# A change to a kernel

A Trainium2 kernel in raw Bass. Each change is traced through the code before it is run; then its result is given, and at the end why.

## The inputs

From the reference program:

~~~python
kernel_name = 'mk_seq_preln_d2_jaxref_r8_4c7b14'
~~~

The reference program's inputs, by name, type and shape:

~~~text
L0_attn_z: float32 [4, 1024, 128]
L0_attn_W_qkv: float32 [384, 128]
L0_ffn_w_gate: float32 [352, 128]
L0_ffn_w_up: float32 [352, 128]
L0_ffn_w_down: float32 [128, 352]
L1_attn_w_qkv: float32 [384, 128]
L1_attn_w_out: float32 [128, 128]
L1_attn_b_out: float32 [128]
L1_ffn_router_w: float32 [128, 8]
L1_ffn_w1: float32 [8, 128, 512]
L1_ffn_w2: float32 [8, 512, 128]
L1_ffn_bias: float32 [1, 1, 128]
~~~

## The kernel

This version passes the check below. Parts that the changes do not touch are left out, as marked.

~~~python
from contextlib import ExitStack
import numpy as np
import concourse.bass as bass
from concourse import mybir
F32 = mybir.dt.float32
BF16 = mybir.dt.bfloat16
I32 = mybir.dt.int32
U32 = mybir.dt.uint32
ALU = mybir.AluOpType
ACT = mybir.ActivationFunctionType
AX = mybir.AxisListType
B, N, D = 4, 1024, 128
H, DH = 16, 8
P = 128
# ... lines 15 to 17 left out
CH = 512
NCH = TOK // CH
TC = CH // P
HG = 4
G = B * H // HG
# ... lines 23 to 27 left out
SCALE = float(DH) ** -0.5
# ... lines 29 to 49 left out
        self.engine, self.sem, self.n = engine, sem, 0
# ... lines 51 to 71 left out
class FfnWeights:
    def __init__(self, p, c):
        nc = p.nc
        def sb(name, shape):
            return c.enter_context(nc.sbuf_tensor(name, shape, F32))
# ... lines 77 to 115 left out
class Projection:
    RING, STORES = 3, 4
    def __init__(self, p, c, sb, sem, stacks, fw, rows, arena, area, banks):
# ... lines 119 to 126 left out
        self.part = [area[:, self.RING * CH + i * PART:self.RING * CH + (i + 1) * PART].bitcast(BF16).rearrange(
            "p (j n) -> p j n", j=PARTS) for i in range(self.STORES - 1)] + [fw.spare]
# ... lines 129 to 136 left out
        self.s_st = [sem(f"parts_stored{i}") for i in range(self.STORES)]
        self.U = 2 * NCH
# ... lines 139 to 144 left out
    def wait_stored(self, engine):
        for i in range(self.STORES):
            engine.wait_ge(self.s_st[i], 16 * len(range(i, self.U, self.STORES)))
# ... lines 148 to 189 left out
    def scalar(self, act):
# ... lines 191 to 211 left out
        def first_part(u):
            if u >= self.STORES:
                act.wait_ge(self.s_st[u % self.STORES], 16 * (u // self.STORES))
            act.wait_ge(self.s_q, u + 1)
            act.activation(self.part[u % self.STORES][:, 0, :], self.psQ[u % 2][:, :], ACT.Copy).then_inc(self.s_p0, 1)
        def second_part(u):
            act.wait_ge(self.s_rest, u + 1)
            act.activation(self.part[u % self.STORES][:, 1, :], self.rest[:, u % self.RING, :], ACT.Copy).then_inc(self.s_p1, 1)
# ... lines 220 to 235 left out
    def vector(self, dve, between):
# ... lines 237 to 250 left out
        def take_rest(u):
# ... lines 252 to 254 left out
            dve.tensor_tensor(self.rest[:, u % self.RING, :], self.psQ[u % 2][:, :], self.part[u % self.STORES][:, 0, :],
# ... lines 256 to 271 left out
    def gpsimd(self, pool):
# ... lines 273 to 276 left out
        made = Chain(pool, s_made)
        made.link(pool.memset(p.ident[:, :], 0.0))
        ch.inc(pool.affine_select(out=p.ident[:, :], in_=p.ident[:, :], compare_op=ALU.not_equal, fill=1.0,
                                  base=0, pattern=[[-1, P]], channel_multiplier=1))
        made.inc(pool.memset(p.identb[:, :], 0.0))
        made.link(pool.memset(p.maskb[:, :], MASKED))
# ... lines 283 to 287 left out
        for u in range(self.U):
            pool.wait_ge(self.s_p1, u + 1)
            pool.tensor_tensor(self.part[u % self.STORES][:, 2, :], self.rest[:, u % self.RING, :],
                               self.part[u % self.STORES][:, 1, :], ALU.subtract).then_inc(self.s_p2, 1)
# ... lines 292 to 295 left out
    def sync(self, sp, x, w_qkv, w_gate, w_up, w_down):
# ... lines 297 to 305 left out
        for u in range(self.U):
# ... lines 307 to 317 left out
            sp.dma_start((p.qs, p.ks)[k][:, b * D:(b + 1) * D, at:at + CH].rearrange("j p n -> p j n"),
                         self.part[u % self.STORES][:, :, :]).then_inc(self.s_st[u % self.STORES], 16)
# ... lines 320 to 419 left out
def inverse_deviation(dve, ch, p, ts, mv, ve, rstd, tmp):
# ... lines 421 to 423 left out
    ch.link(dve.tensor_scalar(ve[:, :], mv[:, :, 1], EPS, None, ALU.add))
    ch.link(dve.tensor_scalar(rstd[:, :].bitcast(I32), ve[:, :].bitcast(I32), -0.5, RSQRT_BITS, ALU.mult, ALU.add))
    ch.link(dve.tensor_scalar(ve[:, :], ve[:, :], -0.5, None, ALU.mult))
    for _ in range(3):
        ch.link(dve.tensor_tensor(tmp[:, :], rstd[:, :], rstd[:, :], ALU.mult))
        ch.link(dve.tensor_tensor(tmp[:, :], tmp[:, :], ve[:, :], ALU.mult))
        ch.link(dve.scalar_tensor_tensor(rstd[:, :], tmp[:, :], 1.5, rstd[:, :], ALU.add, ALU.mult))
def softmax_phase(p, stacks, rotary, fw, xn, x, w_qkv, w_gate, w_up, w_down, s_zm, s_zs):
# ... lines 432 to 436 left out
    RING = 3
# ... lines 438 to 447 left out
    def pair_behind(g, slot):
        ahead = slot - (PAIRS // 2 - LEAD)
        g, m = (g, PAIRS + ahead) if ahead < 0 else (g + 1, ahead)
        return (g, m) if g < G else None
    order = [("pair", 0, m) for m in range(PAIRS // 2 + 1)] + [("turn", 0, 0)]
    order += [("pair", 0, m) for m in range(PAIRS // 2 + 1, PAIRS // 2 + LEAD)]
    for g in range(G):
        for slot in range(2 * HALVES):
# ... lines 456 to 459 left out
            if slot == 2 * TURN_AT[0] and g + 1 < G:
# ... lines 461 to 463 left out
    order.append(("merge", G - 1, 0))
    use = {x: n for n, x in enumerate(order)}
    with ExitStack() as c:
        def sb(name, shape, dt=F32):
            return c.enter_context(nc.sbuf_tensor(name, shape, dt))
        def sem(name):
            return c.enter_context(nc.semaphore(name))
# ... lines 471 to 480 left out
        psS = [c.enter_context(nc.psum_tensor(f"psS{i}", [P, CH], F32)) for i in range(RING)]
# ... lines 482 to 484 left out
        s_s, s_e = sem("scores_made"), sem("exps_done")
# ... lines 486 to 494 left out
        project = Projection(p, c, sb, sem, stacks, fw, xn, arena, area,
                             [psS[0][:, :], psS[1][:, :], psS[2][:, :], psO[:, :]])
        project.s_made = sem("constants_made")
        block = c.enter_context(nc.Block())
        LAST, spare = (G - 1) * UNITS + (TURN_AT[1] + 1) * HG, psM[use["merge", G - 1, 0] % 2]
        last_banks = [psS[(LAST + i) % RING][:, :] for i in range(RING)] + [spare[:, i, :] for i in range(2)]
        def score_bank(u):
            return psS[u % RING][:, :] if u < LAST else last_banks[(u - LAST) % len(last_banks)]
# ... lines 503 to 512 left out
        def _(pe):
# ... lines 514 to 537 left out
            def two_scores(g, half, i):
                cq, j = half // TB, half % TB
                u0 = (g * HALVES + half) * HG + i
                for part, (q, k) in enumerate(((tq[g % 3], tk[g % 3]), (xq[g % 2], xk[g % 2]))):
                    for n in range(2):
                        u, h = u0 + n, HEADS[i + n]
                        if part == 0:
                            before = last_user(u)
                            if before is None and u >= RING:
                                pe.wait_ge(s_r, use["turn", G - 1, 1] + 1)
                            elif before is not None:
                                pe.wait_ge(s_e, before + 1)
# ... lines 550 to 554 left out
                        if part == 1:
                            ins.then_inc(s_s, 1)
            def av(g, half, part):
                n = g * HALVES + half
                cq, j = half // TB, half % TB
                if part == 0:
# ... lines 561 to 564 left out
                    pe.wait_ge(s_e, (n + 1) * HG)
# ... lines 566 to 574 left out
            def exp_group(g):
                pe.wait_ge(stacks.s_lr[g % 2], stacks.REST_LOAD * (g // 2 + 1))
                for half in range(HALVES):
                    if half == TURN_AT[1]:
                        max_turn(g, 1)
                    if half == TURN_AT[0] and g + 1 < G:
# ... lines 581 to 614 left out
            for g in range(G):
                exp_group(g)
            for part in range(2):
                av(G - 1, HALVES - 1, part)
            merge_turn(G - 1)
        @block.scalar
        def _(act):
# ... lines 622 to 627 left out
            for g in range(G):
                for half in range(HALVES):
# ... lines 630 to 632 left out
                    for i, h in enumerate(HEADS):
                        u = n * HG + i
                        act.wait_ge(s_s, u + 1)
                        act.activation(pr[n % SLOTS_P][:, h, :], score_bank(u), ACT.Exp,
                                       scale=SCALE).then_inc(s_e, 1)
# ... lines 638 to 645 left out
            keep(G - 1, 1)
        @block.vector
        def _(dve):
# ... lines 649 to 668 left out
            def merge(g):
# ... lines 670 to 683 left out
                dve.tensor_tensor(xs, xs, y[:, :, :].rearrange("p (t h) d -> p t (h d)", t=TB), ALU.add).then_inc(s_mg, 1)
# ... lines 685 to 707 left out
            for kind, g, m in order[PAIRS // 2:]:
                if kind == "pair":
                    reduce_pair(g, m)
                elif kind == "turn":
                    shift_parts(g, m)
                    if g == G - 1 and m:
# ... lines 714 to 719 left out
        def _(pool):
# ... lines 721 to 742 left out
            for g in range(2, G + 1):
                shift_parts(g - 1, 0)
                if g < G:
                    pool.wait_ge(s_av, (g - 1) * HALVES)
                    stacks.fill(pool, g % 2, g)
                    for i in range((g - 2) * FILLS // (G - 2), (g - 1) * FILLS // (G - 2)):
# ... lines 749 to 752 left out
        def _(sp):
# ... lines 754 to 759 left out
            for g in range(G):
                store_shift(g, 0)
                if g:
                    sp.wait_ge(s_s, g * UNITS)
                else:
                    stacks.load_tops(sp, 1)
                if g + 1 < G:
                    stacks.load_rests(sp, g + 1)
                if g + 2 < G:
# ... lines 769 to 779 left out
NDEN = HG * TB
QUAD_ORDER = [("wide", 0), ("lone", 0), ("wide", 1), ("wide", 2), ("wide", 3), ("lone", 1)]
def causal_order():
    d = DENS_FIRST
    seq = [("den", x % HG, x // HG) for x in range(d)]
    for i, num in enumerate(NUMS):
        seq.append(num)
        upto = DENS_FIRST + (i + 1) * (NDEN - DENS_FIRST) // len(NUMS)
        seq += [("den", x % HG, x // HG) for x in range(d, upto)]
        d = upto
    return seq
def causal_sums(seq):
    at, free = {}, 0
    for i, num in enumerate(NUMS):
        kind, n, h = num
        if kind == "wide" and h < HG - 1:
            continue
        free = max(free, seq.index(num) + 3)
# ... lines 798 to 810 left out
def round_fp4(dve, ch, v, amax, rs, magic):
    ch.link(round_scales(dve, ch, v, amax, rs, magic))
    ch.link(dve.tensor_tensor(v, v, magic, ALU.add))
# ... lines 814 to 818 left out
def paced(tasks, banks, kept, patient=()):
# ... lines 820 to 822 left out
    while left:
# ... lines 824 to 839 left out
        _, begin, at, t = best
        label, kind, cost, needs, first = t
# ... lines 842 to 846 left out
        if kind in ("slot", "vector"):
            vector = end
        if kind == "slot":
            bank[bank.index(min(bank))] = end + 0.5
# ... lines 851 to 908 left out
    return [(("bias", n), "vector", 1.3, [("apply", n, "p", 0), ("apply", n, "p", 1)], 0.0)]
def sent_tasks(b, c):
    if 2 * b + c < 3:
        return []
    earlier, half = divmod(2 * b + c - 3, 2)
    return [("send", earlier, 1, half * TC + TC - 1)]
def choice_tasks(b, first):
    tasks = []
    for c in range(2):
        tasks.append((("fy", b, c), "slot", 0.7, [("m", b * HG + HG - 1, c), ("fo", b, c - 1)], first))
        tasks.append((("fo", b, c), "slot", 0.7, [("fy", b, c), ("bias", b)], first))
        tasks.append((("stats_out", b, c), "vector", 1.2, [("fo", b, c)], first))
    share = 1.0 if b < B - 1 else 0.6
    earlier = ("ps", b - 1)
    for cs in [(0, 1)] if b < B - 1 else [(0,), (1,)]:
        of = (b,) if b < B - 1 else (b,) + cs
        norm = ("norm", b, "r") + of[1:]
        tasks.append((norm, "vector", 3.8 * share, [("stats_out", b, c) for c in cs] + [earlier], first))
        for c in cs:
            tasks.append((("apply", b, "r", c), "vector", 1.4, [norm] + sent_tasks(b, c), first))
        for c in cs:
            tasks.append((("rt", b, c), "slot", 0.7, [("apply", b, "r", c), ("l", b, c - 1)], first))
            tasks.append((("l", b, c), "slot", 0.2, [("rt", b, c)], first))
        tasks.append((("top",) + of, "vector", 0.5, [("l", b, c) for c in cs], first))
        tasks.append((("choice_exp",) + of, "other", 2.5, [("top",) + of], first))
        tasks.append((("choose",) + of, "vector", 8.0 * share, [("choice_exp",) + of], first))
        for c in cs:
            tasks.append((("base", b, c), "vector", 0.7, [("apply", b, "r", c), ("base", b, c - 1)], first))
        earlier = ("ps",) + of
        tasks.append((earlier, "slot", 3.0, [("choose",) + of], first))
        last = [earlier] + [("base", b, c) for c in cs]
        for k, i in [(k, i) for c in cs for k in range(2 if b < B - 1 else 1) for i in range(c * TC, (c + 1) * TC)]:
            tasks.append((("send", b, k, i), "other", 2.2 if b < B - 1 else 0.2, last, first))
            last = [("send", b, k, i)]
    return tasks
def sent_half(send, b, c):
    return send[:, (2 * b + c) % 3, :, :]
def send_row(p, pool, send, slots, b, k, i, s_sent):
    pool.indirect_dma_start(p.taken[:, :], bass.IndirectOffsetOnAxis(ap=slots[:, k, b * TB + i:b * TB + i + 1], axis=0),
                            sent_half(send, b, i // TC)[:, i % TC, :], None, bounds_check=SLOTS - 1, oob_is_err=False).then_inc(s_sent[k][b % 2], 16)
def late_phase(p, fw, xn, stacks, send, slots, experts, s_sent, s_out, rotary, w_qkv, w_out, b_out, router, out_bias, out):
    nc = p.nc
    seq = causal_order()
    sums = causal_sums(seq)
    U = len(seq)
    place = {s: i for i, s in enumerate(seq)}
# ... lines 955 to 961 stand in the diff
    merge_at = max(after) - U + 2.0
    tasks, patient = [], set()
    for b in range(B):
        if b:
            tasks += middle_tasks(b, U)
        tasks += bias_task(b)
        for g in range(b * HG, min((b + 1) * HG, G - 1)):
            tasks += merge_tasks(g, (g + 1) * U + merge_at)
        if b < B - 1:
            choice = choice_tasks(b, (b + 1) * HG * U + merge_at)
            tasks += choice
            patient |= {t[0] for t in choice if t[0][0] not in ("fy", "fo")}
    first_half = (G - 1) * U + 2.0 + max(place["den", HG - 1, TC - 1], *[u for u, cq in after.items() if cq == 0])
    last = merge_tasks(G - 1, first_half, (0,)) + choice_tasks(B - 1, first_half)
    early = [t for t in last if (t[0][3] < TC if t[0][0] == "send" else t[0][-1] == 0)]
    body = paced(tasks + early, 1, kept, patient)
    plans = [paced(middle_tasks(0, U), 7, []), [x for x in body if x[0] < G * U - 4.0]]
    given = {x for _, x in plans[1]}
    rest = [t for t in tasks + last + merge_tasks(G - 1, 0.0, (1,)) if t[0] not in given]
    plans.append(paced([t[:4] + (0.0,) for t in rest], 7, []))
    SLOT_KINDS = ("wq", "x", "g", "u", "h", "d", "px", "a", "s", "v", "m", "fy", "fo", "rt", "l", "ps")
    use, bank_of, earlier = {}, [], []
    for i, plan in enumerate(plans):
        n0 = len(bank_of)
        for _, label in plan:
            if label[0] in SLOT_KINDS:
                k = len(bank_of)
                use[label] = k
                ring = 1 if i == 1 else 7
                bank_of.append((k - n0) % ring)
                earlier.append(max((x for x in range(k) if bank_of[x] == bank_of[k]), default=None))
    LEAD_SLOTS = sum(1 for _, x in plans[0] if x[0] in SLOT_KINDS)
    by_act, kept_at, counts = set(), {}, {"dve": 0, "act": 0}
    for label, k in use.items():
        act_keeps = label[1] == 0 and label[0] in ("x", "h", "px", "wq")
        if act_keeps:
            by_act.add(label)
        engine = "act" if act_keeps else "dve"
        counts[engine] += 1
        kept_at[label] = (engine, counts[engine])
    slot_label = list(use)
    lead_kept = {e: max(kept_at[x][1] for x in slot_label[:LEAD_SLOTS] if kept_at[x][0] == e) for e in ("act", "dve")}
    rows_at, units, hq_at = {}, [], {}
    for plan in plans:
        for _, label in plan:
            if label[0] == "round_x":
                rows_at["x", label[1], label[2]] = len(rows_at) + 1
            if label[0] == "apply" and label[2] != "f":
                rows_at["px" if label[2] == "p" else "rt", label[1], label[3]] = len(rows_at) + 1
            if label[0] in ("a", "s"):
                units.append(label)
            if label[0] == "round_h" and (label[1] or label[2] >= SHARED):
                hq_at[label[1:]] = len(hq_at) + 1
    unit_at = {x: i for i, x in enumerate(units)}
    base_at = {x: i for i, x in enumerate([label[1:] for plan in plans for _, label in plan if label[0] == "base"])}
    choice_at = {x: i + 1 for i, x in enumerate([label[1:] for plan in plans for _, label in plan if label[0] == "choose"])}
    with ExitStack() as c:
        def sb(name, shape, dt=F32):
            return c.enter_context(nc.sbuf_tensor(name, shape, dt))
        def sem(name):
# ... lines 1022 to 1028 stand in the diff
        area, magic = fw.area, sb("l_magic", [P, 2 * I])
        gate = area[:, :].rearrange("p (t i) -> p t i", i=I)
        amax, rs = sb("l_amax", [P, 2 * I // QB]), sb("l_rs", [P, 2 * I // QB])
        ht_area = sb("l_ht", [P, HTS * 3 * P])
        ht = ht_area[:, :].rearrange("p (t c d) -> p t c d", t=HTS, c=3)
        wg, wd = sb("l_wg", [P, 2, I]), sb("l_wd", [P, 3, D])
        tab = sb("l_tab", [P, 2, N])
        rot, rot2 = area[:, 0:CH], area[:, CH:2 * CH]
        rest = area[:, 2 * CH:4 * CH].rearrange("p (b n) -> p b n", b=2)
        PART = PARTS * CH // 2
        part = [x.bitcast(BF16).rearrange("p (j n) -> p j n", j=PARTS) for x in (
            area[:, 4 * CH:4 * CH + PART], ht_area[:, 0:PART], ht_area[:, PART:2 * PART])]
        w = sb("l_w", [P, 5, D])
        y, yt, rt = sb("l_y", [P, TB, D]), sb("l_yt", [P, CH]), sb("l_rt", [P, CH])
        wo, bias, rw = sb("l_wo", [P, D]), sb("l_bias", [P, D]), sb("l_router", [P, E])
        bias2 = sb("l_out_bias", [P, D])
        means, stds = [sb(f"l_mv{i}", [P, TB, 2]) for i in range(2)], [sb(f"l_rstd{i}", [P, TB]) for i in range(2)]
        l_ve, l_tmp = sb("l_ve", [P, TB]), sb("l_tmp", [P, TB])
        rd = sb("l_rden", [P, NDEN])
        tri, ones = sb("r_tri", [P, P]), sb("r_ones", [P, P])
        ids_i, ids = sb("r_ids_i", [P, E], I32), sb("r_ids", [P, E])
        top, total = sb("r_top", [P, TB]), sb("r_total", [P, TB])
        lg, e = sb("r_logits", [P, TB, E]), sb("r_ex", [P, TB, E])
        best, which = sb("r_best", [P, TB, 8]), sb("r_which", [P, TB, 8], U32)
        whichf = sb("r_whichf", [P, 2, TB])
        hot, before = sb("r_hot", [P, 2, TB, E]), sb("r_before", [P, 2, TB, E])
        taken, pos, full = sb("r_taken", [P, 2, E]), sb("r_pos", [P, 2, TB]), sb("r_full", [P, 2, TB])
        psS = [c.enter_context(nc.psum_tensor(f"cpsS{i}", [P, 2, CH], F32)) for i in range(3)]
        psO = c.enter_context(nc.psum_tensor("cpsO", [P, CH], F32))
        psB = c.enter_context(nc.psum_tensor("cpsB", [P, CH], F32))
        banks = [psB[:, :]] + [psS[i][:, j, :] for i in range(3) for j in range(2)]
        raw = y[:, 0:4, :]
        s_f, s_kd, s_ka = sem("banks_filled"), sem("banks_kept_by_dve"), sem("banks_kept_by_act")
        s_d, s_rows, s_si, s_hq = sem("dve_steps"), sem("rows_ready"), sem("gates_made"), sem("hidden_quantised")
        s_bl, s_bt = sem("gates_blended"), sem("first_gates_bent")
        s_hs, s_hp = sem("hidden_scaled"), sem("first_hidden_steps")
        s_y, s_p1, s_p2 = sem("quotients_ready"), sem("part1_made"), sem("part2_made")
        s_p0, s_rest = sem("part0_made"), sem("rests_made")
        s_st = [sem(f"parts_stored{i}") for i in range(STORES)]
        s_vk, s_sub, s_ex = sem("values_kept"), sem("logits_shifted"), sem("choice_exps_done")
        s_hot, s_slot, s_c, s_who = sem("choices_made"), sem("slots_made"), sem("constants_made"), sem("token_numbers_made")
        s_w, s_tab, s_wt, s_wk = sem("weights_loaded"), sem("tables_loaded"), sem("weights_turned"), sem("weights_kept")
        s_s, s_e = sem("cscores_made"), sem("cexps_done")
        s_av, s_ev, s_oz = sem("chunks_summed"), sem("csums_kept"), sem("psO_cleared")
        s_base = sem("base_made")
        block = c.enter_context(nc.Block())
# ... lines 1075 to 1104 left out
        def _(pe):
# ... lines 1106 to 1116 left out
            def scores(g, u):
                n = g * U + u
                kind, x, y_ = seq[u]
                if n >= 3:
                    pe.wait_ge(s_e, n - 2)
                if u in (0, DENS_FIRST):
                    pe.wait_ge(s_ld[u > 0][g % 2], LOAD * (g // 2 + 1))
                to = psS[n % 3]
                if kind == "den":
                    q, k = stacks.stacks[0][g % 2], stacks.stacks[1][g % 2]
                    for kh in range(2):
                        ins = pe.matmul(to[:, kh, :], q[:, x, y_ * P:(y_ + 1) * P], k[:, x, kh * CH:(kh + 1) * CH],
                                        start=True, stop=True)
                elif kind == "wide":
                    cq, halves = WIDE[x]
                    for half, pieces in enumerate(halves):
                        for j, col in pieces:
                            a = first_column(cq, j)
                            ins = part_of(g, cq, j, y_, to[:, half, col:col + CH - a])
# ... lines 1136 to 1139 left out
                ins.then_inc(s_s, 1)
            def chunk_sum(g, kind, x, chunk):
# ... lines 1142 to 1147 left out
                pe.wait_ge(s_e, g * U + last + 1)
# ... lines 1149 to 1152 left out
                for j, col in parts:
                    a = first_column(cq, j)
                    for h in range(HG):
                        rhs = pr[QUAD_ORDER.index((kind, x)) % 2][:, h, chunk, col:col + CH - a]
# ... lines 1157 to 1168 left out
            def fill(label):
# ... lines 1170 to 1176 left out
                if kind == "d_head":
                    begun.add(whole)
# ... lines 1179 to 1191 left out
                elif kind in ("g", "u"):
# ... lines 1193 to 1196 left out
                    ins = pe.matmul(to[:, 0:I], xt[:, t * P:(t + 1) * P], wg[:, "gu".index(kind), :], start=True, stop=True)
# ... lines 1198 to 1266 left out
            for g in range(G):
# ... lines 1268 to 1277 left out
            for u in sorted(sums):
                if u >= U:
                    chunk_sum(G - 1, *sums[u])
            pe.wait_ge(s_e, G * U)
# ... lines 1282 to 1284 left out
        def _(act):
# ... lines 1286 to 1307 left out
            def part0(label):
                u = unit_at[label]
                act.wait_ge(s_f, use[label] + 1)
                if u >= STORES:
                    act.wait_ge(s_st[u % STORES], 16 * (u // STORES))
                act.activation(part[u % STORES][:, 0, :], bank(label), ACT.Copy).then_inc(s_p0, 1)
            def work(label):
                kind, n = label[:2]
                if kind == "bend":
                    wait_kept(act, ("g", n, TB - 1))
                    if label[2]:
                        act.wait_ge(s_bl, blends(n, 0))
                    act.activation(bent, gate[:, label[2] * TC:(label[2] + 1) * TC, :], ACT.Tanh, scale=0.5).then_inc(s_si, 1)
                elif kind == "g" and n == 0:
                    if label[2] == 0:
                        keep_down()
                    act.wait_ge(s_f, use[label] + 1)
                    act.activation(first_bent(label[2]), bank(label)[:, 0:I], ACT.Tanh, scale=0.5).then_inc(s_bt, 1)
                elif kind in ("a", "s") and n == 0:
                    u = unit_at[label]
                    if u == 0:
                        part0(units[0])
                    if kind == "a":
                        act.wait_ge(s_kd, kept_at[label][1])
                    else:
                        if u + 1 < 8:
                            part0(units[u + 1])
                        act.wait_ge(s_rest, u // 2 + 1)
                    act.activation(part[u % STORES][:, 1, :], rest[:, u % 2, :], ACT.Copy).then_inc(s_p1, 1)
                elif kind == "choice_exp":
                    act.wait_ge(s_sub, choice_at[label[1:]])
                    mine = e[:, tiles_in(label), :]
                    act.activation(mine, mine, ACT.Exp).then_inc(s_ex, 1)
                elif label in by_act:
                    act.wait_ge(s_f, use[label] + 1)
                    if kind == "wq":
                        keep_square(bank(label))
                        act.sem_inc(s_ka, 1)
                    elif kind in ("x", "px"):
                        cc = label[2]
                        if kind == "px":
                            wait_read(act, ("u", n, cc * TC + TC - 1))
                        act.activation(xt[:, cc * CH:(cc + 1) * CH], bank(label), ACT.Copy).then_inc(s_ka, 1)
                    else:
                        t = label[2]
                        if t >= TC:
                            wait_read(act, ("d", n, t // TC - 1))
                        act.activation(ht[:, t % HTS, :, :], bank(label)[:, 0:3 * P].rearrange("p (c d) -> p c d", c=3),
                                       ACT.Copy).then_inc(s_ka, 1)
            def exps(g, u):
                kind, x, y_ = seq[u]
# ... lines 1359 to 1369 stand in the diff
                older, other = QUAD_ORDER[quad - 2], g if quad >= 2 else g - 1
                if y_ == 0 and other >= 0:
                    act.wait_ge(s_av, other * SUMS + done[older[0], older[1], 1 if older[0] == "wide" else 0])
                act.wait_ge(s_s, n + 1)
                if kind == "wide":
                    act.activation(pr[quad % 2][:, y_, :, :], psS[n % 3][:, :, :], ACT.Exp, scale=SCALE).then_inc(s_e, 1)
                else:
                    act.activation(pr[quad % 2][:, :, 0, 0:LONE],
                                   psS[n % 3][:, :, :].rearrange("p b (h n) -> p (b h) n", n=LONE), ACT.Exp,
                                   scale=SCALE).then_inc(s_e, 1)
            keep_weights()
            for _, label in plans[0]:
                work(label)
            todo = list(plans[1])
            for g in range(G):
                for u in range(U):
                    exps(g, u)
                    while todo and todo[0][0] <= g * U + u:
                        work(todo.pop(0)[1])
            for _, label in todo:
                work(label)
            for _, label in plans[2]:
                work(label)
        @block.vector
        def _(dve):
            ch = Chain(dve, s_d)
            applied, rounded = [], []
            def norm(n, kind, tiles=slice(0, TB)):
                ts = range(n * TB, (n + 1) * TB)[tiles]
                mv, rstd = means[kind == "r"][:, tiles, :], stds[kind == "r"][:, tiles]
                ve, tmp = l_ve[:, tiles], l_tmp[:, tiles]
                if applied:
                    dve.wait_ge(s_rows, len(applied))
                dve.wait_ge(s_d, ch.n)
                inverse_deviation(dve, ch, p, ts, mv, ve, rstd, tmp)
            def apply(n, kind, cc):
                mv, rstd = means[kind == "r"], stds[kind == "r"]
                if kind == "r":
                    wait_sent(dve, n, cc)
                if kind == "p":
                    wait_read(dve, ("x", n, cc))
                if kind == "f" and n:
                    wait_read(dve, ("px", n - 1, cc))
                for i in range(cc * TC, (cc + 1) * TC):
                    to = sent_half(send, n, cc)[:, i % TC, 0:D] if kind == "r" else xn[:, i, :]
                    ins = dve.tensor_scalar(to, p.X[:, n * TB + i, :], mv[:, i, 0:1], rstd[:, i:i + 1], ALU.subtract, ALU.mult)
# ... lines 1416 to 1447 left out
            def add_rows(n, cc, label):
                xs = p.X[:, n * TB + cc * TC:n * TB + (cc + 1) * TC, :].rearrange("p t d -> p (t d)")
                dve.tensor_tensor(xs, xs, bank(label), ALU.add).then_inc(s_kd, 1)
            def stats_of(n, cc):
                for t in tiles_of(n, cc):
                    ch.inc(dve.bn_stats(p.stats[:, t, :], p.X[:, t, :]))
            def two_parts(u, src, release):
                at = part[u % STORES]
                if u >= 2:
                    dve.wait_ge(s_p2, u - 1)
                if u >= 8 or release is None:
                    if u >= STORES:
                        dve.wait_ge(s_st[u % STORES], 16 * (u // STORES))
                    ch.link(dve.tensor_copy(at[:, 0, :], src))
                ins = dve.tensor_tensor(rest[:, u % 2, :], src, at[:, 0, :], ALU.subtract)
                if release is not None:
                    ins.then_inc(s_kd, 1)
                elif u < 8:
                    ins.then_inc(s_rest, 1)
                    dve.wait_ge(s_rest, u // 2 + 1)
                else:
                    ch.link(ins)
                if u >= 8:
                    if release is not None:
                        dve.wait_ge(s_kd, release)
                    dve.tensor_copy(at[:, 1, :], rest[:, u % 2, :]).then_inc(s_p1, 1)
            def plain_unit(label):
                n, cc, k = label[1:]
                at = cc * CH
                dve.wait_ge(s_tab, 32)
                if n == 0:
                    dve.wait_ge(s_p0, unit_at[label] // 2 + 1)
                ch.link(dve.tensor_tensor(rot[:, :], bank(label), tab[:, 0, at:at + CH], ALU.mult))
                two_parts(unit_at[label], bank(label), kept_at[label][1])
            def turned_unit(label):
                n, cc, k = label[1:]
                at = cc * CH
                dve.tensor_tensor(rot2[:, :], bank(label), tab[:, 1, at:at + CH], ALU.mult).then_inc(s_kd, 1)
                dve.wait_ge(s_kd, kept_at[label][1])
                ch.link(dve.tensor_tensor(rot[:, :], rot[:, :], rot2[:, :], ALU.add))
                two_parts(unit_at[label], rot[:, :], None)
            def merge(label):
                g, half = label[1:]
                b, hg = g // HG, g % HG
                dve.wait_ge(s_e, g * U + place["den", HG - 1, (half + 1) * TC - 1] + 1)
                if g:
# ... lines 1494 to 1499 stand in the diff
                    wait_read(dve, ("fy", b - 1, half))
                dve.wait_ge(s_f, use[label] + 1)
                r = rd[:, mine].rearrange("p (t h) -> p t h", h=HG).unsqueeze(3).broadcast_to(
                    [P, TC, HG, DH])
                src = bank(label).rearrange("p (t h w) -> p t h w", t=TC, w=VW)[:, :, :, 0:DH]
                to = y[:, half * TC:(half + 1) * TC, hg * HG * DH:(hg + 1) * HG * DH].rearrange("p t (h d) -> p t h d", d=DH)
                dve.tensor_tensor(to, src, r, ALU.mult).then_inc(s_kd, 1)
                if hg == HG - 1:
                    dve.wait_ge(s_kd, kept_at[label][1])
                    dve.engine_nop().then_inc(s_y, 1)
            def add_bias(b):
                dve.wait_ge(s_w, 16 * 5)
                dve.wait_ge(s_rows, len(applied))
                xs = p.X[:, b * TB:(b + 1) * TB, :]
                ch.link(dve.tensor_tensor(xs, xs, bias[:, :].unsqueeze(1).broadcast_to([P, TB, D]), ALU.add))
            def add_base(b, cc):
                h = 2 * b + cc
                dve.wait_ge(s_w, 16 * 5)
                if h >= 3:
                    dve.wait_ge(s_out[h % 3], 16 * (h // 3))
                first = b * TB + cc * TC
                dve.tensor_tensor(sent_half(send, b, cc)[:, :, WHO + 1:ROW], p.X[:, first:first + TC, :],
                                  bias2[:, :].unsqueeze(1).broadcast_to([P, TC, D]), ALU.add).then_inc(s_base, 1)
            def stats_out(b, cc):
                dve.wait_ge(s_kd, kept_at["fo", b, cc][1])
                stats_of(b, cc)
            def shift_logits(label):
                b, tiles = label[1], tiles_in(label)
                dve.wait_ge(s_kd, kept_at["l", b, (label[2:] or (1,))[0]][1])
                ch.link(dve.tensor_reduce(top[:, tiles], lg[:, tiles, :], AX.X, ALU.max))
                dve.tensor_tensor(e[:, tiles, :], lg[:, tiles, :], bc(top[:, tiles], E), ALU.subtract).then_inc(s_sub, 1)
            def choose(label):
                b, tiles = label[1], tiles_in(label)
                lo, hi = tiles.start, tiles.stop
                dve.wait_ge(s_ex, choice_at[label[1:]])
                ch.link(dve.tensor_reduce(total[:, tiles], e[:, tiles, :], AX.X, ALU.add))
                ch.link(dve.reciprocal(total[:, tiles], total[:, tiles]))
                ch.link(dve.tensor_tensor(e[:, tiles, :], e[:, tiles, :], bc(total[:, tiles], E), ALU.mult))
                for t in range(lo, hi):
                    ch.inc(dve.max(best[:, t, :], e[:, t, :]))
                dve.wait_ge(s_d, ch.n)
                for t in range(lo, hi):
                    ch.inc(dve.max_index(which[:, t, :], best[:, t, :], e[:, t, :]))
                dve.wait_ge(s_d, ch.n)
                for c in range(tiles.start // TC, tiles.stop // TC):
# ... lines 1545 to 1556 left out
                for t in range(lo + 1, hi + 1):
                    to = before[:, :, t, :] if t < TB else taken[:, :, :]
                    ch.link(dve.tensor_tensor(to, before[:, :, t - 1, :], hot[:, :, t - 1, :], ALU.add))
                dve.engine_nop().then_inc(s_hot, 1)
            def make_slots(label):
# ... lines 1562 to 1567 left out
                ch.link(dve.tensor_reduce(pos[:, :, tiles], hot[:, :, tiles, :], AX.X, ALU.add))
                ch.inc(dve.tensor_scalar(full[:, :, tiles], pos[:, :, tiles], float(CAP), float(4 * SLOTS), ALU.is_ge, ALU.mult))
                ch.inc(dve.tensor_scalar(whichf[:, 0, tiles], whichf[:, 0, tiles], float(CAP), None, ALU.mult))
                ch.link(dve.tensor_scalar(whichf[:, 1, tiles], whichf[:, 1, tiles], float(CAP), float(E * CAP), ALU.mult, ALU.add))
                ch.link(dve.tensor_tensor(pos[:, :, tiles], pos[:, :, tiles], full[:, :, tiles], ALU.add))
                ch.link(dve.tensor_tensor(pos[:, :, tiles], pos[:, :, tiles], whichf[:, :, tiles], ALU.add))
                dve.tensor_copy(slots[:, :, b * TB + tiles.start:b * TB + tiles.stop], pos[:, :, tiles]).then_inc(s_slot, 1)
            def work(label):
# ... lines 1576 to 1591 left out
                elif kind == "blend":
                    dve.wait_ge(s_si, (n - 1) * 2 + label[2] + 1)
                    at = slice(label[2] * TC, (label[2] + 1) * TC)
                    dve.scalar_tensor_tensor(gate[:, at, :], bent, 1.0, gate[:, at, :], ALU.add, ALU.mult).then_inc(s_bl, 1)
# ... lines 1596 to 1607 left out
                elif kind in SLOT_KINDS and label not in by_act:
# ... lines 1609 to 1617 left out
                    elif kind == "g":
                        if cc == 0:
                            for i in range(STORES):
                                dve.wait_ge(s_st[i], 16 * len(range(i, 8 * n, STORES)))
                        if n:
                            dve.tensor_copy(gate[:, cc, :], bank(label)[:, 0:I]).then_inc(s_kd, 1)
                        else:
                            dve.wait_ge(s_bt, cc + 1)
                            dve.scalar_tensor_tensor(gate[:, cc, :], first_bent(cc), 1.0, bank(label)[:, 0:I],
                                                     ALU.add, ALU.mult).then_inc(s_kd, 1)
                    elif kind == "u":
                        if n:
                            dve.wait_ge(s_bl, blends(n, cc))
                        else:
                            wait_kept(dve, ("g", n, cc))
                        dve.scalar_tensor_tensor(gate[:, cc, :], bank(label)[:, 0:I], 0.5, gate[:, cc, :],
                                                 ALU.mult, ALU.mult).then_inc(s_kd, 1)
                    elif kind == "h":
                        if cc >= TC:
                            wait_read(dve, ("d", n, 0))
                        dve.tensor_copy(ht[:, cc % HTS, :, :], bank(label)[:, 0:3 * P].rearrange("p (c d) -> p c d", c=3)
                                        ).then_inc(s_kd, 1)
                    elif kind in ("d", "fo"):
                        add_rows(n, cc, label)
                    elif kind == "a":
                        plain_unit(label)
                    elif kind == "s":
                        turned_unit(label)
                    elif kind == "v":
                        if n >= 2:
                            dve.wait_ge(stacks.s_v, HG * (n - 1))
                        at = (n % 2) * HG
                        dve.tensor_copy(values[:, at:at + HG, cc * TC:(cc + 1) * TC, :].rearrange("p g t w -> p t g w"),
                                        bank(label).rearrange("p (t g w) -> p t g w", t=TC, g=HG)).then_inc(s_kd, 1)
                        if cc == 1:
                            dve.wait_ge(s_kd, kept_at[label][1])
                            dve.engine_nop().then_inc(s_vk, 1)
                    elif kind in ("fy", "rt"):
                        reader, to = ("fo", yt) if kind == "fy" else ("l", rt)
                        if n or cc:
                            wait_read(dve, (reader, n, 0) if cc else (reader, n - 1, 1))
                        dve.tensor_copy(to[:, :], bank(label)).then_inc(s_kd, 1)
                    else:
                        dve.tensor_copy(lg[:, cc * TC:(cc + 1) * TC, :].rearrange("p t e -> p (t e)"),
                                        bank(label)[:, 0:TC * E]).then_inc(s_kd, 1)
            def keep(g, cq):
                dve.wait_ge(s_av, g * SUMS + done["lone", cq, 0])
# ... lines 1665 to 1670 stand in the diff
            for _, label in plans[0]:
                work(label)
# ... lines 1673 to 1678 stand in the diff
                        keep(g, after[u])
                    while todo and todo[0][0] <= g * U + u:
                        work(todo.pop(0)[1])
            for _, label in todo:
                work(label)
            keep(G - 1, 1)
            for _, label in plans[2]:
                work(label)
        @block.gpsimd
        def _(pool):
            cc = Chain(pool, s_c)
            cc.inc(pool.memset(ones[:, :], 1.0))
            cc.inc(pool.memset(tri[:, :], 1.0))
            cc.link(pool.iota(ids_i[:, :], pattern=[[1, E]], base=0, channel_multiplier=0))
            cc.inc(pool.tensor_copy(ids[:, :], ids_i[:, :]))
            cc.inc(pool.affine_select(out=tri[:, :], in_=tri[:, :], compare_op=ALU.is_gt, fill=0.0,
                                      base=0, pattern=[[1, P]], channel_multiplier=-1))
            def fill_values(g):
                n = g // HG
                pool.wait_ge(s_vk, n + 1)
                if g >= 2:
                    pool.wait_ge(s_av, (g - 1) * SUMS)
                pool.tensor_copy(v[g % 2][:, :, :, 0:DH], values[:, g % (2 * HG), :, :].rearrange(
                    "p t (h d) -> p t h d", d=DH)).then_inc(stacks.s_v, 1)
            def work(label):
                kind, n = label[:2]
                if kind in ("a", "s"):
                    u = unit_at[label]
                    pool.wait_ge(s_p1, u + 1)
                    pool.tensor_tensor(part[u % STORES][:, 2, :], rest[:, u % 2, :], part[u % STORES][:, 1, :],
                                       ALU.subtract).then_inc(s_p2, 1)
                elif kind == "round_h" and n == 0 and label[2] < SHARED:
                    v, amax, _, magic = first_hidden(label[2])
                    pool.wait_ge(s_hs, label[2] + 1)
                    steps.link(pool.tensor_tensor(v, v, magic, ALU.add))
                    steps.link(pool.tensor_tensor(v, v, magic, ALU.subtract))
                    steps.inc(pool.tensor_tensor(v, v, bc(amax, QB), ALU.mult))
                elif kind == "load":
                    fill_values(n * HG)
                    if n == 0:
                        fill_values(1)
                elif kind == "send":
                    k, i = label[2:]
                    if k == 0 and i % TC == 0:
                        cc = i // TC
                        wait_sent(pool, n, cc)
                        pool.iota(sent_half(send, n, cc)[:, :, WHO].bitcast(I32), pattern=[[P, TC]], base=n * N + cc * CH,
                                  channel_multiplier=1).then_inc(s_who, 1)
                        pool.wait_ge(s_who, 2 * n + cc + 1)
                    if k == 0 and i % TC == 0 and (n, i // TC) in choice_at or (n,) in choice_at and k == 0 and i == 0:
# ... lines 1729 to 1738 left out
            for g in range(G):
# ... lines 1740 to 1749 left out
        def _(sp):
# ... lines 1751 to 1758 left out
            def first_stack(u):
                sp.wait_ge(stacks.s_clear, stacks.CLEARS)
                for x in (u - 4, u):
                    sp.wait_ge(s_st[x % STORES], 16 * (x // STORES + 1))
                kind, _, _, k = units[u]
                stacks.load_one(sp, 0, 0, k if kind == "a" else 2 + k)
            def work(label):
                kind, n = label[:2]
                if kind in ("a", "s"):
# ... lines 1768 to 1771 left out
                    sp.dma_start(to[:, n * D:(n + 1) * D, cc * CH:(cc + 1) * CH].rearrange("j p n -> p j n"),
                                 part[u % STORES]).then_inc(s_st[u % STORES], 16)
# ... lines 1774 to 1780 left out
                elif kind == "load":
                    U1 = 8 * (n + 1)
                    for i in range(STORES):
                        sp.wait_ge(s_st[i], 16 * len(range(i, U1, STORES)))
# ... lines 1785 to 1788 left out
                    else:
                        sp.wait_ge(s_s, (n * HG - 1) * U)
# ... lines 1791 to 1794 left out
            for g in range(G):
                for u in range(U):
                    if u == 1 and g == G - 1:
                        sp.wait_ge(s_s, g * U)
                        experts.load(sp)
                    if u == 1 and (g + 1) % HG and g:
                        sp.wait_ge(s_s, g * U)
# ... lines 1802 to 1826 left out
def expert_phase(p, send, slots, experts, s_sent, s_out, out):
# ... lines 1828 to 1831 left out
    with ExitStack() as c:
        def sb(name, shape, dt=F32):
            return c.enter_context(nc.sbuf_tensor(name, shape, dt))
        def sem(name):
            return c.enter_context(nc.semaphore(name))
# ... lines 1837 to 1851 left out
        def _(pool):
# ... lines 1853 to 1857 left out
            for s in range(NS):
# ... lines 1859 to 1863 left out
                for t in range(TC):
# ... lines 1865 to 1868 left out
                    else:
                        pool.indirect_dma_start(rows, to, ye[s % KEPT][:, t, :], None, bounds_check=TOK - 1, oob_is_err=False,
                                                compute_op=ALU.add).then_inc(s_sc[s % KEPT], 16)
# ... lines 1872 to 1937 left out
        def _(dve):
# ... lines 1939 to 1943 left out
            def keep_y(s):
# ... lines 1945 to 1950 left out
                if s < E:
                    ins.then_inc(s_yg, 1)
                    dve.wait_ge(s_yg, s + 1)
                    ins = dve.tensor_tensor(ye[s % KEPT][:, :, :], ye[s % KEPT][:, :, :], xe[s % LOADS][:, :, WHO + 1:ROW], ALU.add)
# ... lines 1955 to 1961 left out
def build(nc, ins, outs):
    (z, w_qkv0, w_gate, w_up, w_down, w_qkv1, w_out, b_out, router, w1, w2, bias, cos, sin) = ins
    with ExitStack() as ctx:
        p = Program(nc, ctx)
        s_sent = [[ctx.enter_context(nc.semaphore(f"choice{k}_sent{i}")) for i in range(2)] for k in range(2)]
        with ExitStack() as c0:
# ... lines 1968 to 1970 left out
            with ExitStack() as c:
                values = c.enter_context(nc.sbuf_tensor("values", [P, G, TB, HG * DH], F32))
# ... lines 1973 to 2003 left out
~~~

## The check

Each version is built for the chip and then run in the instruction-level simulator with its race detector on. The run must end, and the outputs must be finite and agree with the reference within bounds. A version can fail by a data race, a semaphore race, a deadlock, NaN or inf, wrong values, a read of memory that it has not written, or a refusal by the build. The simulator fills memory that was never written with NaN and refuses most reads of bytes that still belong to an earlier tile.

## Change 1, to the kernel above

~~~diff
--- before.py
+++ after.py
@@ -955,7 +955,8 @@
     done = {x: i + 1 for i, (_, x) in enumerate(sorted(sums.items()))}
     SUMS = len(done)
     made = [place["den", d % HG, d // HG] for d in range(NDEN)]
-    EX, STORES, HTS = 2, 3, TC
+    STORES, HTS = 3, TC
+    ADDED = [d for d in range(NDEN) if d % 4 == 3]
     LOAD, v, s_ld = stacks.LOAD, stacks.v, stacks.s_ld
     after = {max(u for u, x in sums.items() if x == ("lone", cq, 0)) + 1: cq for cq in range(2)}
     kept = sorted(g * U + u for g in range(G) for u in after)
@@ -1022,7 +1023,8 @@
             return c.enter_context(nc.semaphore(name))
         values = sb("late_values", [P, 2 * HG, TB, HG * DH])
         pr = [sb(f"cprobs{i}", [P, HG, 2, CH]) for i in range(2)]
-        ex = [sb(f"exps{i}", [P, 2, CH], BF16) for i in range(EX)]
+        ex = sb("exps", [P, 2, CH])
+        s_ds = sem("exps_added")
         O = [sb(f"rotary_sums{i}", [P, N]) for i in range(2)]
         den = sb("den", [P, G * NDEN])
         xt = sb("l_xt", [P, N])
@@ -1359,11 +1361,15 @@
                 n = g * U + u
                 if kind == "den":
                     d = y_ * HG + x
-                    if g * NDEN + d >= EX:
-                        act.wait_ge(s_e, made[(d - EX) % NDEN] + (g if d >= EX else g - 1) * U + 1)
+                    if d in ADDED and g < G - 1:
+                        if g or d != ADDED[0]:
+                            act.wait_ge(s_ds, g * len(ADDED) + ADDED.index(d))
+                        act.wait_ge(s_s, n + 1)
+                        act.activation(ex[:, :, :], psS[n % 3][:, :, :], ACT.Exp, scale=SCALE).then_inc(s_e, 1)
+                        return
                     act.wait_ge(s_s, n + 1)
                     at = g * NDEN + d
-                    act.activation(ex[d % EX][:, :, :], psS[n % 3][:, :, :], ACT.Exp, scale=SCALE,
+                    act.activation(psS[n % 3][:, :, :], psS[n % 3][:, :, :], ACT.Exp, scale=SCALE,
                                    accum_out=den[:, at:at + 1]).then_inc(s_e, 1)
                     return
                 quad = QUAD_ORDER.index((kind, x))
@@ -1494,6 +1500,8 @@
                     dve.wait_ge(s_kd, kept_at["m", g - 1, half][1])
                 elif half == 0:
                     wait_read(dve, ("wq", 0))
+                if g < G - 1:
+                    dve.wait_ge(s_ds, (g + 1) * len(ADDED))
                 mine = slice(half * TC * HG, (half + 1) * TC * HG)
                 ch.link(dve.reciprocal(rd[:, mine], den[:, g * NDEN + mine.start:g * NDEN + mine.stop]))
                 if b and hg == 0:
@@ -1665,6 +1673,11 @@
                 if cq == 0 and g >= 2:
                     wait_read(dve, ("m", g - 2, 1))
                 dve.tensor_copy(O[g % 2][:, cq * CH:(cq + 1) * CH], psO[:, :]).then_inc(s_ev, 1)
+            def add_exps(g, d, u):
+                dve.wait_ge(s_e, g * U + u + 1)
+                at = g * NDEN + d
+                dve.tensor_tensor_reduce(ex[:, 0, :], ex[:, 0, :], ex[:, 1, :], 1.0, 0.0, ALU.add, ALU.add,
+                                         den[:, at:at + 1]).then_inc(s_ds, 1)
             for to in banks[4:] + banks[:4]:
                 dve.memset(to[FC[2][1]:P, 2 * P:3 * P], 0.0).then_inc(s_oz, 1)
             dve.memset(psO[:, :], 0.0).then_inc(s_oz, 1)
@@ -1673,6 +1686,9 @@
             todo = list(plans[1])
             for g in range(G):
                 for u in range(U):
+                    n, (kind, x, y_) = g * U + u - 1, seq[u - 1]
+                    if 0 <= n < (G - 1) * U and kind == "den" and y_ * HG + x in ADDED:
+                        add_exps(n // U, y_ * HG + x, n % U)
                     if g and u + U in after:
                         keep(g - 1, after[u + U])
                     if u in after:
~~~

### Trace

1. The hunks, in the diff's order.
 - Constants: `EX` goes; `ADDED = [d for d in range(NDEN) if d % 4 == 3]` arrives.
 - Allocation: two BF16 `exps{i}` tiles become one F32 `ex` of `[P, 2, CH]`; semaphore `s_ds` is new.
 - `exps` on ScalarE: ADDED denominators of groups below `G - 1` go to `ex` without an accumulator; all others are exponentiated in place in `psS[n % 3]`, with `accum_out`. The wait on `s_e` through `made` goes.
 - `merge` on VectorE: a wait on `s_ds` before the reciprocal of `den`.
 - New `add_exps` on VectorE: `tensor_tensor_reduce` over the halves of `ex` into a `den` column.
 - VectorE main loop: calls `add_exps` one slot after the unit.

2. Sizes. `CH` is 512, so the old tiles took 2 x 2 x 512 x 2 = 4096 bytes per partition, and the new one takes 2 x 512 x 4 = 4096. SBUF use does not move. The phase's printed semaphores number about forty with the new one, and the Trainium skill gives 256 per core; those of the outer phases are not all printed. No printed line still uses `EX`, and `made` merely loses a reader.

3. Indices. `N` = 1024 and `P` = 128 give 8 tiles per batch, so `NDEN` = 4 x 8 = 32 and `ADDED` = 3, 7, ..., 31, eight entries. `causal_order` emits `("den", x % HG, x // HG)` for x rising from 0 to 31, and `d = y_ * HG + x` recovers that counter. So ADDED units occur in index order within a group, at least four units apart, across a group border too (31, then 3 of the next group).

4. Are all `den` columns written? For g < `G - 1`, 24 columns come from `accum_out` and 8 from `add_exps`, with `at = g * NDEN + d` on both sides. For g = `G - 1`, `d in ADDED and g < G - 1` is false, so all 32 come from ScalarE. VectorE's guard `n < (G - 1) * U` draws the same border. At `g = 0, u = 0`, n is -1 and is rejected, although `seq[-1]` is read in Python. At `u = 0` of a later group, n is the last unit of the group before, and `n // U`, `n % U` give that group and U - 1. The last add of group `G - 2` is therefore still issued, at slot 0 of `G - 1` at the latest.

5. Can ScalarE overwrite `ex` while VectorE uses it? In group 0, d = 3 writes with no wait, the first use. d = 7 waits `s_ds` >= 1, d = 31 waits >= 7. In group 1, d = 3 waits >= 8, the count after group 0's last add. In group `G - 2`, d = 31 waits 8(G - 2) + 7. Each value counts exactly the adds before this write, all from one engine in order. Both halves and the in-place result `ex[:, 0, :]` are finished when the increment fires on completion. This side is ordered.

6. Can VectorE read `ex` too early? `add_exps` waits `s_e >= g * U + u + 1`. Every call of `exps` increments `s_e` once on ScalarE, so that value means unit u of group g has completed. The next ScalarE write of `ex` needs this add's `s_ds`, so even a late VectorE sees the right tile. In value, exp of both halves is written, the halves are added, and the sum over 512 columns equals the old sum over 1024.

7. The in-place PSUM write. `psS` tiles are F32, so the 4-byte rule for ScalarE writes in the Trainium skill's PSUM page is met. Unit n writes `psS[n % 3]`, which PE next writes at unit n + 3 after `pe.wait_ge(s_e, n + 3 - 2)`, that is n + 1 completions: unit n is over. That wait guarded a read and now guards a write as well. VectorE work inside the body uses a ring of one bank, `banks[0]` = `psB`, so no other engine enters that bank meanwhile. After the body, PE waits `s_e >= G * U` before the last plan.

8. Could the leftovers in `psS`, now exponentials, be exponentiated again? That needs a score unit that leaves columns unwritten. A `den` unit writes both 512-column halves with `start=True`. For the others, the tables `WIDE` and `LONE` are not printed. The piece width `CH - a` for causal blocks gives 512, 384, 256 and 128: 512 and 384 + 128 fill the wide halves, and the lone form views the tile as four runs of `LONE`, one 256 per head. Four wides and two lones account for all blocks exactly. No gap appears in what is printed. The memset rows of the banks already received full-partition scores before, and they remain finite.

9. Does VectorE wait on itself for ever in `merge`? It waits `s_ds >= (g + 1) * 8`, fed only by its own earlier instructions, so the eight adds of group g must be earlier in its queue. The last, d = 31, is issued no later than slot (g + 1)U, before that slot's `todo`. `merge_tasks` receives `(g + 1) * U + merge_at` with `merge_at = max(after) - U + 2`, thus gU + `max(after)` + 2. At most about two dens follow the last numerator, since (32 - DENS_FIRST) is spread over the numerators. If lone 1 is last, its index is at least U - 3; `causal_sums` uses index + 3, and `after` adds 1, giving at least U + 1. Merge stands at slot (g + 1)U + 3 or later, behind the add. The body of `merge_tasks` is left out, but its merge also follows the kept sums. Merges left for the last plan come after every add, and `G - 1` skips the wait.

10. Does the pair `s_e` and `s_ds` close a cycle? ScalarE at an ADDED unit j needs the add of the previous ADDED unit k <= j - 4. VectorE issues that at slot k + 1 <= j - 3, needing only its own slots up to k first. Those `todo` entries wait for ScalarE labels of slots <= k and for PE work around slot k; ScalarE can run through k + 3 without the add of k. PE's `scores` needs units three back, also available. `keep` at its slot needs sums one slot older. The dependencies followed here point to earlier slots or stay within one, so likely no cycle forms. PE's loop lines 1268-1277 are left out, but three units of slack cover a small lead.

11. Operand legality. `tensor_tensor_reduce` takes two F32 SBUF tensors of the same partitions, F32 output in place, element by element, and a `[P, 1]` F32 accumulator. Both inputs begin in quadrant 0, so the different-quadrant hazard does not arise. The Trainium skill does not say how the builder orders the arguments `1.0, 0.0, ALU.add, ALU.add`; as scale, initial value and two ops they read sensibly. The `den` read is behind the `s_ds` completion wait, which matters because VectorE's automatic DRAIN after each op does not make a same-engine read safe.

12. Python names. The loop binds `n`, `kind`, `x`, `y_` local to the VectorE function; its printed helpers bind their own. `ex` collides with neither `e` nor `s_ex`.

13. Weighing up: no printed line yields a race, a self-wait or a changed value. The riskiest new access is the rewrite of the single `ex` buffer, closed by `act.wait_ge(s_ds, g * len(ADDED) + ADDED.index(d))`. What remains is the unseen merge pacing and the instruction's builder form. The forecast is a pass.

Verdict before the run: it passes the check (chance of passing: 77 in 100).

### Result

The version passed the check. It also gave the right result on a Trainium2 chip.

## Why change 1 passed

A near version deadlocked:

~~~text
DeadlockException: Deadlock detected!
simulate(): machine quiescent with 24 timeline(s) still parked — deadlock:
  core 0 I-13179: parked on SemWait { wait: SyncWait { sync_type: semaphore, id: 195, ant_name: Some("cexps_done"), wait_mode: sem_ge_imm, wait_value: Some(54), wait_reg: None }, receive_overhead_ns: 29 }
  core 0 I-18140: parked on SemWait { wait: SyncWait { sync_type: semaphore, id: 163, ant_name: Some("exps_added"), wait_mode: sem_ge_imm, wait_value: Some(8), wait_reg: None }, receive_overhead_ns: 4 }
[cut]
~~~

From that version to this one:

~~~diff
--- before.py
+++ after.py
@@ -1687,11 +1687,11 @@
             for g in range(G):
                 for u in range(U):
+                    n, (kind, x, y_) = g * U + u - 1, seq[u - 1]
+                    if 0 <= n < (G - 1) * U and kind == "den" and y_ * HG + x in ADDED:
+                        add_exps(n // U, y_ * HG + x, n % U)
                     if g and u + U in after:
                         keep(g - 1, after[u + U])
                     if u in after:
                         keep(g, after[u])
-                    kind, x, y_ = seq[u - 1]
-                    if u and kind == "den" and y_ * HG + x in ADDED and g < G - 1:
-                        add_exps(g, y_ * HG + x, u - 1)
                     while todo and todo[0][0] <= g * U + u:
                         work(todo.pop(0)[1])
~~~

The easiest place to break it is the last ADDED denominator of a group. `causal_order` ends with `upto` = NDEN, so the sequence closes on d = 31, and 31 % 4 == 3. VectorE adds a unit one slot later, so this one falls due at slot u = 0 of the next group. The passing code reaches it with `n, (kind, x, y_) = g * U + u - 1, seq[u - 1]` and `0 <= n < (G - 1) * U`, and takes its group as `n // U`.

The near version tests `if u and kind == "den"` and so skips u = 0. Each group below `G - 1` then gets seven adds where `len(ADDED)` promises eight. `exps_added` stops at 7 in group 0, while ScalarE's d = 3 of group 1 and the first `merge` both require 8. That is the parked wait on `exps_added` for 8. The message does not say which of the two it is.

The wait on `cexps_done` for 54 fits U = 50 (32 denominators, 16 wide and 2 lone units). With d = 3 at place 3 it is unit 53, and its add waits for 54; so does PE before unit 56. ScalarE being the stalled engine is likely.

The near diff also moves the add ahead of `keep`. No run separates that effect. The rule comes from the code: a wait needs as many increments as its constant counts.

The trace in hindsight. The forecast was right. Step 4 decided it: "`n // U`, `n % U` give that group and U - 1" is the very case that the near version lost. Step 9 then placed "The last, d = 31" no later than slot (g + 1)U, ahead of the merge. The trace did not note that d = 31 always sits at U - 1, which makes the slot-0 case certain.

Steps 8, 9 and 10 rested partly on left-out lines (the piece tables, the body of `merge_tasks`, the PE loop), and step 11 on a guess at the argument order. The pass, in the simulator and on the chip, settles the builder form and the pacing for this program.

To carry over. When a consumer handles each unit one slot late inside a per-group loop, follow the group's last unit across the border. Count that every group still issues as many increments as its waits expect.
